# Rework of the attention phase's software pipeline: filler budgeting, the lag of the value matmuls, stage windows, finer pauses in the close and router stages, and buffering of the transposed queries

A Trainium2 kernel in Tile, reviewed for correctness before it was run.

## The reference

~~~python
import numpy as np
import jax
import jax.numpy as jnp
def _softmax(x, axis=-1):
    return jax.nn.softmax(x, axis=axis)
def _gelu(x):
    return jax.nn.gelu(x, approximate=True)
def _silu(x):
    return jax.nn.silu(x)
def _sigmoid(x):
    return jax.nn.sigmoid(x)
def _layernorm(x, axis=-1, eps=1e-05):
    m = jnp.mean(x, axis=axis, keepdims=True)
    v = jnp.var(x, axis=axis, keepdims=True)
    return (x - m) / jnp.sqrt(v + eps)
def _scatter_add(tgt, idx, src, axis=0):
    return tgt.at[idx].add(src)
def _segment_sum(src, seg, n):
    return jax.ops.segment_sum(src, seg, n)
kernel_name = 'mk_xattn_ffn_d1_seqx_r4_061976'
def setup_inputs(seed: int=0):
    np.random.seed(seed)
    _w = jnp.asarray
    def _rec_inputs():
        import jax
        import jax.numpy as jnp
        _rk = jax.random.key(seed)
        x = 7.22e-05 + 1 * jax.random.normal(jax.random.fold_in(_rk, 1), (8, 256, 512), jnp.float32)
        _lenS = 256 - jax.random.randint(jax.random.fold_in(_rk, 7), (8,), 0, max(1, 256 // 4) + 1, jnp.int32)
        _lenS2 = 256 - jax.random.randint(jax.random.fold_in(_rk, 8), (8,), 0, max(1, 256 // 4) + 1, jnp.int32)
        _ctx_2048P = jax.random.normal(jax.random.fold_in(_rk, 11), (8, 16, 512), jnp.float32)
        _ctx_2048c = jax.random.dirichlet(jax.random.fold_in(_rk, 511), 0.3 * jnp.ones((16,), jnp.float32), (8, 256))
        _ctx_2048t = jnp.einsum('bsk,bkd->bsd', _ctx_2048c, _ctx_2048P)
        _ctx_2048t = _ctx_2048t * jax.lax.rsqrt(jnp.mean(jnp.square(_ctx_2048t)) + 1e-12) * 0.953939
        ctx_2048 = 4.13588e-05 + 0.999923 * (_ctx_2048t + 0.3 * jax.random.normal(jax.random.fold_in(_rk, 611), (8, 256, 512), jnp.float32))
        return (x, ctx_2048)
    x, ctx_2048 = _rec_inputs()
    def _L0_xattn_setup():
        import jax, jax.numpy as jnp
        import numpy as np
        import math
        EMBED = 512
        HEADS = 32
        GROUPS = 8
        GROUP_HEADS = HEADS // GROUPS
        HEAD_DIM = EMBED // HEADS
        B, S = (4, 256)
        key = jax.random.key(seed)
        ks = jax.random.split(key, 8)
        sc = 0.02
        return {'q': jax.random.normal(ks[0], (B, S, EMBED), jnp.float32), 'k': jax.random.normal(ks[1], (B, S, EMBED), jnp.float32), 'v': jax.random.normal(ks[2], (B, S, EMBED), jnp.float32), 'Wq': jax.random.normal(ks[3], (EMBED, EMBED), jnp.float32) * sc, 'Wk': jax.random.normal(ks[4], (GROUPS * HEAD_DIM, EMBED), jnp.float32) * sc, 'Wv': jax.random.normal(ks[5], (GROUPS * HEAD_DIM, EMBED), jnp.float32) * sc, 'Wfc': jax.random.normal(ks[6], (EMBED, EMBED), jnp.float32) * sc, 'bfc': jnp.zeros((EMBED,), jnp.float32)}
    _L0_xattn_all = _L0_xattn_setup()
    _L0_xattn_in = {k: v for k, v in _L0_xattn_all.items() if k in ('Wq', 'Wk', 'Wv', 'Wfc', 'bfc')}
    del _L0_xattn_all
    def _L0_ffn_setup():
        import jax, jax.numpy as jnp
        import numpy as np
        N_EXPERTS = 8
        TOP_K = 2
        N_GROUP = 4
        TOPK_GROUP = 2
        ROUTED_SCALE = 1.0
        def _group_limited_topk(scores):
            T, N = scores.shape
            E = N // N_GROUP
            group_scores = scores.reshape(T, N_GROUP, E).max(axis=-1)
            _, gidx = jax.lax.top_k(group_scores, TOPK_GROUP)
            gmask = jax.nn.one_hot(gidx, N_GROUP, dtype=scores.dtype).sum(1)
            smask = jnp.repeat(gmask, E, axis=1)
            masked = jnp.where(smask > 0, scores, jnp.zeros((), scores.dtype))
            topk_w, topk_i = jax.lax.top_k(masked, TOP_K)
            return (topk_w, topk_i)
        key = jax.random.key(seed)
        ks = jax.random.split(key, 8)
        B, S, H, F, FS, N = (2, 256, 512, 352, 704, N_EXPERTS)
        std = jnp.float32(0.02)
        return {'hidden_states': jax.random.normal(ks[0], (B, S, H), jnp.float32), 'gate_weight': jax.random.normal(ks[1], (N, H), jnp.float32) * std, 'gate_w': jax.random.normal(ks[2], (N, F, H), jnp.float32) * std, 'up_w': jax.random.normal(ks[3], (N, F, H), jnp.float32) * std, 'down_w': jax.random.normal(ks[4], (N, H, F), jnp.float32) * std, 'sh_gate_w': jax.random.normal(ks[5], (FS, H), jnp.float32) * std, 'sh_up_w': jax.random.normal(ks[6], (FS, H), jnp.float32) * std, 'sh_down_w': jax.random.normal(ks[7], (H, FS), jnp.float32) * std}
    _L0_ffn_all = _L0_ffn_setup()
    _L0_ffn_in = {k: v for k, v in _L0_ffn_all.items() if k in ('gate_weight', 'gate_w', 'up_w', 'down_w', 'sh_gate_w', 'sh_up_w', 'sh_down_w')}
    del _L0_ffn_all
    return {'x': x, 'ctx_2048': ctx_2048, 'L0_xattn_Wq': _L0_xattn_in['Wq'], 'L0_xattn_Wk': _L0_xattn_in['Wk'], 'L0_xattn_Wv': _L0_xattn_in['Wv'], 'L0_xattn_Wfc': _L0_xattn_in['Wfc'], 'L0_xattn_bfc': _L0_xattn_in['bfc'], 'L0_ffn_gate_weight': _L0_ffn_in['gate_weight'], 'L0_ffn_gate_w': _L0_ffn_in['gate_w'], 'L0_ffn_up_w': _L0_ffn_in['up_w'], 'L0_ffn_down_w': _L0_ffn_in['down_w'], 'L0_ffn_sh_gate_w': _L0_ffn_in['sh_gate_w'], 'L0_ffn_sh_up_w': _L0_ffn_in['sh_up_w'], 'L0_ffn_sh_down_w': _L0_ffn_in['sh_down_w']}
def reference(x, ctx_2048, L0_xattn_Wq, L0_xattn_Wk, L0_xattn_Wv, L0_xattn_Wfc, L0_xattn_bfc, L0_ffn_gate_weight, L0_ffn_gate_w, L0_ffn_up_w, L0_ffn_down_w, L0_ffn_sh_gate_w, L0_ffn_sh_up_w, L0_ffn_sh_down_w):
    import jax
    import jax.numpy as jnp
    def _L0_xattn_ref(q, k, v, Wq, Wk, Wv, Wfc, bfc):
        import jax, jax.numpy as jnp
        import numpy as np
        import math
        EMBED = 512
        HEADS = 32
        GROUPS = 8
        GROUP_HEADS = HEADS // GROUPS
        HEAD_DIM = EMBED // HEADS
        B, S = (4, 256)
        N, S_, _ = q.shape
        qh = (q @ Wq.T).reshape(N, S_, HEADS, HEAD_DIM).transpose(0, 2, 1, 3)
        kh = (k @ Wk.T).reshape(N, S_, GROUPS, HEAD_DIM).transpose(0, 2, 1, 3)
        vh = (v @ Wv.T).reshape(N, S_, GROUPS, HEAD_DIM).transpose(0, 2, 1, 3)
        kh = jnp.repeat(kh, GROUP_HEADS, axis=1)
        vh = jnp.repeat(vh, GROUP_HEADS, axis=1)
        score = jnp.einsum('bhqd,bhkd->bhqk', qh, kh) / math.sqrt(HEAD_DIM)
        attn = jax.nn.softmax(score, axis=-1)
        out = jnp.einsum('bhqk,bhkd->bhqd', attn, vh)
        out = out.transpose(0, 2, 1, 3).reshape(N, S_, EMBED)
        return out @ Wfc.T + bfc
    def _L0_ffn_ref(hidden_states, gate_weight, gate_w, up_w, down_w, sh_gate_w, sh_up_w, sh_down_w):
        import jax, jax.numpy as jnp
        import numpy as np
        N_EXPERTS = 8
        TOP_K = 2
        N_GROUP = 4
        TOPK_GROUP = 2
        ROUTED_SCALE = 1.0
        def _group_limited_topk(scores):
            T, N = scores.shape
            E = N // N_GROUP
            group_scores = scores.reshape(T, N_GROUP, E).max(axis=-1)
            _, gidx = jax.lax.top_k(group_scores, TOPK_GROUP)
            gmask = jax.nn.one_hot(gidx, N_GROUP, dtype=scores.dtype).sum(1)
            smask = jnp.repeat(gmask, E, axis=1)
            masked = jnp.where(smask > 0, scores, jnp.zeros((), scores.dtype))
            topk_w, topk_i = jax.lax.top_k(masked, TOP_K)
            return (topk_w, topk_i)
        B, S, H = hidden_states.shape
        h = hidden_states.reshape(-1, H)
        logits = h.astype(jnp.float32) @ gate_weight.astype(jnp.float32).T
        scores = jax.nn.softmax(logits, axis=-1)
        topk_w, topk_i = _group_limited_topk(scores)
        topk_w = (topk_w * ROUTED_SCALE).astype(h.dtype)
        wmat = (jax.nn.one_hot(topk_i, N_EXPERTS, dtype=topk_w.dtype) * topk_w[..., None]).sum(axis=1)
        g = jnp.einsum('th,nfh->ntf', h, gate_w)
        u = jnp.einsum('th,nfh->ntf', h, up_w)
        e = jnp.einsum('ntf,nhf->nth', jax.nn.silu(g) * u, down_w)
        routed = jnp.einsum('nth,tn->th', e, wmat)
        sg = h @ sh_gate_w.T
        su = h @ sh_up_w.T
        shared = jax.nn.silu(sg) * su @ sh_down_w.T
        return (routed + shared).reshape(B, S, H)
    x = x + _L0_xattn_ref(_layernorm(x, axis=-1), ctx_2048, ctx_2048, L0_xattn_Wq, L0_xattn_Wk, L0_xattn_Wv, L0_xattn_Wfc, L0_xattn_bfc)
    x = x + _L0_ffn_ref(_layernorm(x, axis=-1), L0_ffn_gate_weight, L0_ffn_gate_w, L0_ffn_up_w, L0_ffn_down_w, L0_ffn_sh_gate_w, L0_ffn_sh_up_w, L0_ffn_sh_down_w)
    return x
_drawn_inputs = setup_inputs
def setup_inputs(seed=0):
    import zlib
    import numpy as np
    out = dict(_drawn_inputs(seed))
    spreads = {'L0_xattn_bfc': (0.0, 0.1)}
    factors = {'L0_xattn_Wq': 7.54,
     'L0_xattn_Wk': 7.594,
     'L0_ffn_gate_weight': 5.648,
     'L0_ffn_gate_w': 4.899,
     'L0_ffn_up_w': 4.799,
     'L0_ffn_down_w': 4.803,
     'L0_ffn_sh_gate_w': 4.299,
     'L0_ffn_sh_up_w': 4.216,
     'L0_ffn_sh_down_w': 4.208}
    for name, (base, spread) in spreads.items():
        noise = np.random.default_rng([zlib.crc32(name.encode()), seed]).standard_normal(out[name].shape)
        drawn = base * np.exp(spread * noise) if base else spread * noise
        out[name] = jnp.asarray(drawn.astype(out[name].dtype))
    for name, factor in factors.items():
        out[name] = (out[name] * factor).astype(out[name].dtype)
    return out
~~~

## The kernel before

This version passed the check below.

~~~python
from contextlib import ExitStack
import concourse.bass as bass
import concourse.tile as tile
from concourse import mybir
from concourse.masks import make_identity
from concourse._compat import with_exitstack
F32 = mybir.dt.float32
I32 = mybir.dt.int32
ENG = mybir.EngineType
AF = mybir.ActivationFunctionType
ALU = mybir.AluOpType
AX = mybir.AxisListType
P = 128
B, S, D = 8, 256, 512
NT = B * S
NTT = NT // P
NC = D // P
QC = S // P
H, KVH, HD = 32, 8, 16
GH = H // KVH
NG = KVH // 4
KA = HD + 1
N_EXP, F = 8, 352
FS = 704
N_SH = FS // F
FCH = [(0, 128), (128, 128), (256, 96)]
TB = 512
NTB = NT // TB
TOP_K = 2
S_R = NT + P
N_TILE = TOP_K * NT // P - 1 + N_EXP
W = 528
W_ID = D + N_EXP
EPS = 1e-5
PSUM = bass.MemoryType.PSUM
PAUSE = 0.01, False
LAG = 4
UNITS = 8
LEAD = 0.02
@with_exitstack
def xattn_ffn(
    ctx: ExitStack,
    tc: tile.TileContext,
    x: bass.AP,
    ctxT: bass.AP,
    wq: bass.AP,
    wkv: bass.AP,
    wfc: bass.AP,
    bfc: bass.AP,
    wgate: bass.AP,
    wsg: bass.AP,
    wsd: bass.AP,
    wgu: bass.AP,
    wd: bass.AP,
    out: bass.AP,
):
    nc = tc.nc
    ctx.enter_context(tc.manual_schedule(engines={ENG.PE, ENG.Activation, ENG.DVE, ENG.SP}))
    keep = ctx.enter_context(tc.tile_pool(name="keep", bufs=1))
    dram = ctx.enter_context(tc.tile_pool(name="dram", bufs=1, space=bass.MemoryType.DRAM))
    ps_m = ctx.enter_context(tc.tile_pool(name="ps_m", bufs=3, space=PSUM))
    right = ctx.enter_context(ExitStack())
    left = ctx.enter_context(ExitStack())
    ident = keep.tile([P, P], F32, name="ident")
    make_identity(nc, ident)
    t_exp = keep.tile([P, N_TILE], I32, name="t_exp")
    t_row = keep.tile([P, N_TILE], I32, name="t_row")
    t_one = keep.tile([P, N_TILE, N_EXP], F32, name="t_one")
    rows = dram.tile([N_EXP * S_R + P, W], F32, name="rows")
    feed = Shared(right, tc, ps_m, wsg, wsd, out)
    tail = attention(
        left, tc, ps_m, feed, x, ctxT, wq, wkv, wfc, bfc, wgate, out, ident,
        rows, t_exp, t_row, t_one,
    )
    left.close()
    routed(ctx, tc, ps_m, wgu, wd, ident, rows, t_exp, t_row, t_one, out, tail, right)
class Shared:
    TOTAL = (6 * 2 + 2 * 3) * 1.72
    def __init__(self, ph, tc, ps_m, wsg, wsd, out):
        self.nc, self.ps_m, self.wsg, self.wsd, self.out = tc.nc, ps_m, wsg, wsd, out
        wp = ph.enter_context(tc.tile_pool(name="wsh", bufs=1, side="right"))
        self.sums = ph.enter_context(tc.tile_pool(name="sums", bufs=2, side="right"))
        self.act = ph.enter_context(tc.tile_pool(name="act", bufs=1, side="right"))
        self.work = ph.enter_context(tc.tile_pool(name="sg", bufs=2, side="right"))
        self.gu = [
            [wp.tile([P, NC, F], F32, name=f"{n}{e}") for n in ("gate", "up")] for e in range(N_SH)
        ]
        self.down = [wp.tile([P, len(FCH), D], F32, name=f"wsd{e}") for e in range(N_SH)]
        self.hT, self.acc = {}, {}
    def load(self):
        nc = self.nc
        for e in range(N_SH):
            for k in range(2):
                nc.sync.dma_start(self.gu[e][k], self.wsg[e, :, k])
        for e in range(N_SH):
            nc.sync.dma_start(self.down[e], self.wsd[e])
    def pieces(self, b):
        nc, ps_m = self.nc, self.ps_m
        hT = self.hT.pop(b)
        act = self.act.tile([P, N_SH, len(FCH), S], F32, tag="act", name=f"act{b}")
        for e in range(N_SH):
            for fc, (f0, fn) in enumerate(FCH):
                ps = ps_m.tile([P, 2, S], F32, tag="m", name=f"gu{b}_{e}_{fc}")
                for i in range(2):
                    for c in range(NC):
                        nc.tensor.matmul(
                            ps[:fn, i],
                            lhsT=self.gu[e][i][:, c, f0 : f0 + fn],
                            rhs=hT[:, c],
                            start=(c == 0),
                            stop=(c == NC - 1),
                        )
                    if i == 0:
                        yield 1.72, True
                sg = self.work.tile([P, S], F32, tag="sg", name=f"sg{b}_{e}_{fc}")
                nc.scalar.activation(sg[:fn], ps[:fn, 0], AF.Tanh, scale=0.5)
                nc.vector.scalar_tensor_tensor(
                    sg[:fn], sg[:fn], 1.0, ps[:fn, 0], ALU.add, ALU.mult
                )
                nc.vector.scalar_tensor_tensor(
                    act[:fn, e, fc], sg[:fn], 0.5, ps[:fn, 1], ALU.mult, ALU.mult
                )
                yield 1.72, False
        acc = self.acc.pop(b)
        for q in range(QC):
            ps = ps_m.tile([P, D], F32, tag="m", name=f"o{b}_{q}")
            for e in range(N_SH):
                for fc, (_, fn) in enumerate(FCH):
                    nc.tensor.matmul(
                        ps,
                        lhsT=act[:fn, e, fc, q * P : (q + 1) * P],
                        rhs=self.down[e][:fn, fc],
                        start=(e == 0 and fc == 0),
                        stop=(e == N_SH - 1 and fc == len(FCH) - 1),
                    )
                    if (e, fc) in ((0, 1), (1, 0)):
                        yield 1.72, True
            nc.vector.tensor_add(acc[q], ps, acc[q])
            t0 = (b * QC + q) * P
            nc.sync.dma_start(self.out[t0 : t0 + P, :], acc[q])
            yield 1.72, False
class Stage:
    def __init__(self, pieces, total, start, due):
        self.pieces, self.total, self.start, self.due = pieces, total, start, due
        self.cost, self.over, self.open = 0.0, False, False
    def step(self):
        piece = next(self.pieces, None)
        if piece is None:
            self.over, self.open = True, False
            return 0.0
        cost, self.open = piece
        self.cost += cost
        return cost
    def ahead(self, now):
        return self.cost / self.total - (now - self.start) / (self.due - self.start)
class Others:
    def __init__(self):
        self.stages, self.last, self.credit = [], None, 0.0
    def add(self, *stage):
        s = Stage(*stage)
        self.stages.append(s)
        return s
    def step(self, s):
        if self.last and self.last.open:
            s = self.last
        self.credit -= s.step()
        self.last = s
        if s.over:
            self.stages.remove(s)
    def fill(self, now, amount):
        self.credit = min(self.credit, 0.0) + amount
        while self.credit > 0:
            some = [s for s in self.stages if s.start <= now and s.ahead(now) < LEAD]
            if not some:
                break
            some = [s for s in some if s is not self.last] or some
            self.step(min(some, key=lambda s: s.ahead(now)))
    def finish(self, s):
        while not s.over:
            self.step(s)
    def finish_due(self, now):
        for s in [s for s in self.stages if s.due <= now]:
            self.finish(s)
class Copies:
    def __init__(self, nc):
        self.by = {"ACT": nc.scalar.copy, "DVE": nc.vector.tensor_copy}
        self.free = "ACT"
    def __call__(self, dst, src):
        self.by[self.free](dst, src)
def routed(ctx, tc, ps_m, wgu, wd, ident, rows, t_exp, t_row, t_one, out, tail, right):
    nc = tc.nc
    weights = ctx.enter_context(tc.tile_pool(name="weights", bufs=1, reuse_waits="tile"))
    early = ctx.enter_context(tc.tile_pool(name="early", bufs=2, reuse_waits="tile"))
    ps_g = ctx.enter_context(tc.tile_pool(name="ps_g", bufs=2, space=PSUM, reuse_waits="tile"))
    ps_y = ctx.enter_context(tc.tile_pool(name="ps_y", bufs=1, space=PSUM, reuse_waits="tile"))
    wgu_all = weights.tile([P, N_EXP, NC, 2 * F], F32, name="wgu_all")
    wd_all = weights.tile([P, N_EXP, len(FCH), D], F32, name="wd_all")
    because = "worked out on the chip, at most N_EXP - 1 and N_EXP * S_R"
    def value(table, i, engine, top):
        return nc.values_load(
            table[0:1, i : i + 1],
            engines=(engine,),
            min_val=0,
            max_val=top,
            skip_runtime_bounds_check_because=because,
        )
    def up_weights(e):
        nc.sync.dma_start(wgu_all[:, e], wgu[e])
    def down_weights(e):
        nc.sync.dma_start(wd_all[:, e], wd[e])
    xs, xTs, acts, aTs, exps, w1s, ids = {}, {}, {}, {}, {}, {}, {}
    def load(i):
        first = value(t_row, i, ENG.SP, N_EXP * S_R)
        xs[i] = early.tile([P, W], F32, tag="xs", bufs=3, name=f"xs{i}")
        nc.sync.dma_start(xs[i], rows[bass.ds(first, P), :])
    def turn(i):
        row = xs.pop(i)
        ps = ps_m.tile([P, NC, P], F32, tag="m", name=f"rx{i}")
        for c in range(NC):
            nc.tensor.transpose(ps[:, c], row[:, c * P : (c + 1) * P], ident)
        xTs[i] = early.tile([P, NC, P], F32, tag="xT", name=f"rxT{i}")
        nc.scalar.copy(xTs[i], ps)
        wt = early.tile([P, N_EXP], F32, tag="wt", name=f"rw{i}")
        nc.vector.tensor_mul(wt, row[:, D : D + N_EXP], t_one[:, i])
        w1s[i] = early.tile([P, 1], F32, tag="w1", bufs=5, name=f"rw1_{i}")
        nc.vector.tensor_reduce(w1s[i], wt, AX.X, ALU.add)
        ids[i] = early.tile([P, 1], I32, tag="id", bufs=6, name=f"rid{i}")
        nc.vector.tensor_copy(ids[i], row[:, W_ID : W_ID + 1].bitcast(I32))
    def up(i):
        e = exps[i] = value(t_exp, i, ENG.PE, min(i, N_EXP - 1))
        seen = wgu_all[:, : min(i + 1, N_EXP)]
        gu = [ps_g.tile([P, F], F32, tag=f"g{k}", name=f"rg{i}_{k}") for k in range(2)]
        xT = xTs.pop(i)
        for k in range(2):
            for c in range(NC):
                w = seen[:, bass.ds(e, 1), c, k * F : (k + 1) * F]
                nc.tensor.matmul(
                    gu[k],
                    lhsT=xT[:, c],
                    rhs=w.rearrange("p o f -> p (o f)"),
                    start=(c == 0),
                    stop=(c == NC - 1),
                )
        sg = work.tile([P, F], F32, tag="sg", name=f"rsg{i}")
        nc.scalar.activation(sg, gu[0], AF.Silu)
        acts[i] = work.tile([P, F], F32, tag="act", name=f"ract{i}")
        nc.vector.tensor_mul(acts[i], gu[1], sg)
    def turn_act(i):
        a = acts.pop(i)
        ps = ps_m.tile([P, len(FCH), P], F32, tag="m", name=f"ra{i}")
        for fc, (f0, fn) in enumerate(FCH):
            nc.tensor.transpose(ps[:fn, fc], a[:, f0 : f0 + fn], ident)
        aT = aTs[i] = work.tile([P, len(FCH), P], F32, tag="aT", name=f"raT{i}")
        nc.vector.tensor_copy(aT[:, :2], ps[:, :2])
        nc.vector.tensor_copy(aT[: FCH[2][1], 2], ps[: FCH[2][1], 2])
    def down(i):
        e = exps.pop(i)
        seen = wd_all[:, : min(i + 1, N_EXP)]
        o = ps_y.tile([P, D], F32, tag="y", name=f"ro{i}")
        aT = aTs.pop(i)
        for fc, (_, fn) in enumerate(FCH):
            w = seen[:fn, bass.ds(e, 1), fc]
            nc.tensor.matmul(
                o,
                lhsT=aT[:fn, fc],
                rhs=w.rearrange("p o d -> p (o d)"),
                start=(fc == 0),
                stop=(fc == len(FCH) - 1),
            )
        y = work.tile([P, D], F32, tag="y", bufs=3, name=f"ry{i}")
        nc.vector.tensor_scalar(y, o, w1s.pop(i), None, ALU.mult)
        nc.gpsimd.indirect_dma_start(
            out=out,
            out_offset=bass.IndirectOffsetOnAxis(ap=ids.pop(i), axis=0),
            in_=y,
            in_offset=None,
            compute_op=ALU.add,
        )
    up_weights(0)
    up_weights(1)
    for _ in range(2):
        tail.step()
    load(0)
    load(1)
    down_weights(0)
    down_weights(1)
    up_weights(2)
    down_weights(2)
    while tail.cost < 0.8 * tail.total:
        tail.step()
    turn(0)
    while not tail.over:
        tail.step()
    right.close()
    work = ctx.enter_context(
        tc.tile_pool(name="rwork", bufs=2, side="right", reuse_waits="tile")
    )
    for i in range(N_TILE + 2):
        if i + 2 < N_TILE:
            load(i + 2)
        if i + 3 < N_EXP:
            up_weights(i + 3)
            down_weights(i + 3)
        if i + 1 < N_TILE:
            turn(i + 1)
        if i < N_TILE:
            up(i)
        if 0 <= i - 2:
            down(i - 2)
        if 0 <= i - 1 < N_TILE:
            turn_act(i - 1)
def attention(
    ph, tc, ps_m, feed, x, ctxT, wq, wkv, wfc, bfc, wgate, out, ident,
    rows, t_exp, t_row, t_one,
):
    nc = tc.nc
    cp = ph.enter_context(tc.tile_pool(name="aconst", bufs=1))
    p1 = ph.enter_context(tc.tile_pool(name="p1", bufs=1))
    p2 = ph.enter_context(tc.tile_pool(name="p2", bufs=2))
    p3 = ph.enter_context(tc.tile_pool(name="p3", bufs=3))
    small = ph.enter_context(tc.tile_pool(name="small", bufs=2))
    late = ph.enter_context(tc.tile_pool(name="late", bufs=1))
    ps_s = ph.enter_context(tc.tile_pool(name="ps_s", bufs=1, space=PSUM))
    ps_av = ph.enter_context(tc.tile_pool(name="ps_av", bufs=1, space=PSUM))
    nc.scalar.preload_act_table_set("exp_and_others")
    before = late.tile([P, P], F32, name="before")
    ones = late.tile([P, P], F32, name="ones")
    nc.gpsimd.memset(ones, 1.0)
    nc.gpsimd.affine_select(
        out=before,
        in_=ones,
        compare_op=ALU.is_gt,
        fill=0.0,
        base=0,
        pattern=[[1, P]],
        channel_multiplier=-1,
    )
    numbers = late.tile([P, N_EXP + NTT], I32, name="numbers")
    nc.gpsimd.iota(numbers[:, :N_EXP], pattern=[[S_R, N_EXP]], base=0, channel_multiplier=0)
    nc.gpsimd.iota(numbers[:, N_EXP:], pattern=[[P, NTT]], base=0, channel_multiplier=1)
    number_f = late.tile([P, 1], F32, name="number_f")
    nc.vector.tensor_copy(number_f, numbers[:, N_EXP : N_EXP + 1])
    first = late.tile([P, N_EXP], F32, name="first")
    nc.vector.tensor_copy(first, numbers[:, :N_EXP])
    count = late.tile([P, N_EXP], F32, name="count")
    nc.gpsimd.memset(count, 0.0)
    empty = late.tile([P, W], F32, name="empty")
    nc.gpsimd.memset(empty, 0.0)
    nc.gpsimd.iota(
        empty[:, W_ID : W_ID + 1].bitcast(I32), pattern=[[0, 1]], base=NT, channel_multiplier=1
    )
    mhalf = late.tile([P, QC], F32, name="mhalf")
    nc.gpsimd.memset(mhalf, -0.5)
    lower = late.tile([P, N_EXP, N_EXP], F32, name="lower")
    nc.gpsimd.memset(lower, 1.0)
    nc.gpsimd.affine_select(
        out=lower,
        in_=lower,
        compare_op=ALU.is_gt,
        fill=0.0,
        base=0,
        pattern=[[1, N_EXP], [-1, N_EXP]],
        channel_multiplier=0,
    )
    nm = [cp.tile([P, NG, GH, P], F32, name=f"nm{qc}") for qc in range(QC)]
    for t in nm:
        nc.gpsimd.memset(t, 0.0)
    vs = [cp.tile([P, QC, KVH, 32], F32, name=f"v{i}") for i in range(3)]
    for t in vs:
        nc.gpsimd.memset(t, 1.0)
    qtok = [cp.tile([P, NG * GH, 4, 32], F32, name=f"qtok{qc}") for qc in range(QC)]
    for t in qtok:
        nc.gpsimd.memset(t, 0.0)
    ktok = cp.tile([P, QC, KVH, 32], F32, name="ktok")
    nc.gpsimd.memset(ktok, 1.0)
    def load_tiles(pool, b, key, bufs):
        tiles = []
        for q in range(QC):
            t = pool.tile([P, D], F32, tag=f"{key}{q}", bufs=bufs, name=f"{key}{b}_{q}")
            nc.sync.dma_start(t, x[(b * QC + q) * P : (b * QC + q + 1) * P, :])
            tiles.append(t)
        return tiles
    def load_batch(b):
        xt = load_tiles(p2, b, "x", 1)
        cT = p2.tile([P, NC, S], F32, tag="cT", name=f"cT{b}")
        nc.sync.dma_start(cT, ctxT[b])
        return xt, cT
    loaded = {0: load_batch(0)}
    wkv_sb = cp.tile([P, NC, 2 * KVH * HD], F32, name="wkv_sb")
    nc.sync.dma_start(wkv_sb, wkv)
    wq_sb = cp.tile([P, NC, D], F32, name="wq_sb")
    nc.sync.dma_start(wq_sb, wq)
    loaded[1] = load_batch(1)
    bfc_sb = cp.tile([P, D], F32, name="bfc_sb")
    nc.sync.dma_start(bfc_sb, bfc.partition_broadcast(P))
    wg_sb = cp.tile([P, NC, N_EXP], F32, name="wg_sb")
    nc.sync.dma_start(wg_sb, wgate)
    wfc_sb = cp.tile([P, NC, D], F32, name="wfc_sb")
    nc.sync.dma_start(wfc_sb, wfc)
    nc.sync.dma_start(out[NT:, :], empty[:, :D])
    nc.sync.dma_start(rows[N_EXP * S_R :, :], empty)
    def moments(mv, tile_, q, key):
        st = small.tile([P, 6], F32, tag="st", name=f"st{key}_{q}")
        nc.vector.bn_stats(st, tile_)
        nc.vector.bn_aggr(mv[:, q], st)
    def normalised(tiles, mv, b, key, width, bufs):
        rstd = small.tile([P, QC], F32, tag=f"rstd{key}", name=f"rstd{key}{b}")
        nc.vector.tensor_scalar(rstd, mv[:, :, 1], EPS, None, ALU.add)
        nc.gpsimd.tensor_tensor(rstd, rstd, mhalf, ALU.pow)
        normed = []
        for q in range(QC):
            n = small.tile([P, width], F32, tag=f"row{key}", bufs=bufs, name=f"ln{key}{b}_{q}")
            nc.vector.tensor_scalar(
                n[:, :D], tiles[q], mv[:, q, 0:1], rstd[:, q : q + 1], ALU.subtract, ALU.mult
            )
            normed.append(n)
        return normed
    def transposed(row, dst, name):
        ps = ps_m.tile([P, NC, P], F32, tag="m", name=name)
        for c in range(NC):
            nc.tensor.transpose(ps[:, c], row[:, c * P : (c + 1) * P], ident)
        copy(dst, ps)
    copy = Copies(nc)
    qTs, kTs, os_, to_route = {}, {}, {}, {}
    def project(b):
        xt, cT = loaded.pop(b)
        mv = small.tile([P, QC, 2], F32, tag="mva", name=f"mva{b}")
        for q in range(QC):
            moments(mv, xt[q], q, f"a{b}")
        normed = normalised(xt, mv, b, "a", D, 2)
        v = vs[b % 3]
        ps = ps_m.tile([P, QC, 2, KVH, HD], F32, tag="m", name=f"pkv{b}")
        for kc in range(QC):
            for c in range(NC):
                nc.tensor.matmul(
                    ps[:, kc].rearrange("p o g d -> p (o g d)"),
                    lhsT=cT[:, c, kc * P : (kc + 1) * P],
                    rhs=wkv_sb[:, c],
                    start=(c == 0),
                    stop=(c == NC - 1),
                )
            if kc == 0:
                yield 1.72, True
        copy(ktok[:, :, :, 1:KA], ps[:, :, 0])
        copy(v[:, :, :, :HD], ps[:, :, 1])
        yield 1.72, False
        xT = p1.tile([P, NC, S], F32, tag="xT", name=f"xT{b}")
        for q in range(QC):
            transposed(normed[q], xT[:, :, q * P : (q + 1) * P], f"tx{b}_{q}")
            yield 0.44, False
        kT = p3.tile([P, NG, S], F32, tag="kT", name=f"kT{b}")
        kTs[b] = kT
        ps = ps_m.tile([P, NG, S], F32, tag="m", name=f"tk{b}")
        for G in range(NG):
            for kc in range(QC):
                nc.tensor.transpose(
                    ps[:, G, kc * P : (kc + 1) * P],
                    ktok[:, kc, 4 * G : 4 * G + 4].rearrange("p r d -> p (r d)"),
                    ident,
                )
        copy(kT, ps)
        yield 0.44, False
        for qc in range(QC):
            ps = ps_m.tile([P, NG * GH * 4, HD], F32, tag="m", name=f"pq{b}_{qc}")
            for c in range(NC):
                nc.tensor.matmul(
                    ps.rearrange("p h d -> p (h d)"),
                    lhsT=xT[:, c, qc * P : (qc + 1) * P],
                    rhs=wq_sb[:, c],
                    start=(c == 0),
                    stop=(c == NC - 1),
                )
                if c == 1:
                    yield 1.72, True
            to = qtok[qc].rearrange("p g r d -> p (g r) d")
            copy(to[:, :, 1:KA], ps)
            yield 1.72, False
        qT = p3.tile([P, NG, GH, S], F32, tag="qT", bufs=2, name=f"qT{b}")
        qTs[b] = qT
        for qc in range(QC):
            for G in range(NG):
                ps = ps_m.tile([P, GH, P], F32, tag="m", name=f"tq{b}_{qc}_{G}")
                for j in range(GH):
                    nc.tensor.transpose(
                        ps[:, j], qtok[qc][:, G * GH + j].rearrange("p r d -> p (r d)"), ident
                    )
                copy(qT[:, G, :, qc * P : (qc + 1) * P], ps)
                yield 0.44, False
    def unit(k):
        b, k = divmod(k, UNITS)
        G, k = divmod(k, UNITS // NG)
        return b, G, k // QC * 2, k % QC
    def maxima(k):
        b, G, j0, qc = unit(k)
        qT, kT = qTs[b], kTs[b]
        ps = ps_s.tile([P, 4, 2, S], F32, tag="s", name=f"s1_{b}_{G}_{qc}_{j0}")
        for j in range(2):
            for r in range(4):
                band = slice(32 * r, 32 * r + KA)
                nc.tensor.matmul(
                    ps[:, r, j],
                    lhsT=qT[band, G, j0 + j, qc * P : (qc + 1) * P],
                    rhs=kT[band, G],
                    start=True,
                    stop=True,
                )
        to = nm[qc][:, G, j0 : j0 + 2].rearrange("p j (r x) -> p r j x", x=32)
        nc.vector.tensor_reduce(to[:, :, :, 0], ps, AX.X, ALU.max, negate=True)
    def place(k):
        b, G, j0, _ = unit(k)
        ps = ps_m.tile([P, 2, S], F32, tag="m", name=f"tn{b}_{G}_{j0}")
        for j in range(2):
            for qc in range(QC):
                nc.tensor.transpose(ps[:, j, qc * P : (qc + 1) * P], nm[qc][:, G, j0 + j], ident)
        nc.vector.tensor_add(qTs[b][:, G, j0 : j0 + 2], ps, qTs[b][:, G, j0 : j0 + 2])
    def weights(k):
        b, G, j0, kc = unit(k)
        if k % UNITS == 0:
            os_[b] = [
                p2.tile([P, D], F32, tag=f"o{qc}", name=f"o{b}_{qc}") for qc in range(QC)
            ]
        qT, kT = qTs[b], kTs[b]
        ps = ps_s.tile([P, 4, 2, S], F32, tag="s", name=f"s2_{b}_{G}_{kc}_{j0}")
        for r in range(4):
            band = slice(32 * r, 32 * r + KA)
            nc.tensor.matmul(
                ps[:, r],
                lhsT=kT[band, G, kc * P : (kc + 1) * P],
                rhs=qT[band, G, j0 : j0 + 2],
                start=True,
                stop=True,
            )
        ex = p2.tile([P, 4, 2, S], F32, tag="ex", name=f"ex{b}_{G}_{kc}_{j0}")
        nc.scalar.activation(ex, ps, AF.Exp, scale=HD**-0.5)
        return ex
    avs = {}
    def values(k, ex):
        b, G, j0, kc = unit(k)
        if kc == 0:
            avs[k] = ps_av.tile([P, 2, S], F32, tag="av", name=f"av{b}_{G}_{j0}")
        av = avs[k - kc]
        for r in range(4):
            nc.tensor.matmul(
                av[32 * r : 32 * r + 32],
                lhsT=vs[b % 3][:, kc, 4 * G + r],
                rhs=ex[:, r],
                start=(kc == 0),
                stop=(kc == QC - 1),
            )
        if kc == QC - 1:
            sb = avs[k] = p2.tile([P, 2, S], F32, tag="avs", name=f"avs{b}_{G}_{j0}")
            nc.scalar.copy(sb, av)
    def divide(k):
        b, G, j0, _ = unit(k)
        sb = avs.pop(k)
        ps = ps_m.tile([P, QC, 2, 4, 32], F32, tag="m", name=f"to{b}_{G}_{j0}")
        for qc in range(QC):
            for j in range(2):
                nc.tensor.transpose(
                    ps[:, qc, j].rearrange("p r d -> p (r d)"),
                    sb[:, j, qc * P : (qc + 1) * P],
                    ident,
                )
        rec = small.tile([P, QC, 2, 4, 1], F32, tag="rec", name=f"rec{b}_{G}_{j0}")
        nc.vector.reciprocal(rec, ps[:, :, :, :, HD : HD + 1])
        half = D // NG
        for qc in range(QC):
            to = os_[b][qc][:, G * half : (G + 1) * half].rearrange(
                "p (r j d) -> p j r d", r=4, j=GH
            )
            nc.vector.tensor_mul(
                to[:, j0 : j0 + 2],
                ps[:, qc, :, :, :HD],
                rec[:, qc].to_broadcast([P, 2, 4, HD]),
            )
    def close(b):
        acc = feed.acc[b] = load_tiles(feed.sums, b, "acc", 2)
        for q in range(QC):
            nc.gpsimd.tensor_add(acc[q], acc[q], bfc_sb)
        o = os_.pop(b)
        oTs = []
        for qc in range(QC):
            oTs.append(p2.tile([P, NC, P], F32, tag="oT", name=f"oT{b}_{qc}"))
            transposed(o[qc], oTs[qc], f"too{b}_{qc}")
            yield 0.44, False
        mv = small.tile([P, QC, 2], F32, tag="mvf", name=f"mvf{b}")
        for qc in range(QC):
            ps = ps_m.tile([P, D], F32, tag="m", name=f"fc{b}_{qc}")
            for c in range(NC):
                nc.tensor.matmul(
                    ps,
                    lhsT=oTs[qc][:, c],
                    rhs=wfc_sb[:, c],
                    start=(c == 0),
                    stop=(c == NC - 1),
                )
                if c == 1:
                    yield 1.72, True
            nc.vector.tensor_add(acc[qc], ps, acc[qc])
            moments(mv, acc[qc], qc, f"f{b}")
            yield 1.72, False
        n_rows = normalised(acc, mv, b, "f", W, 4)
        for _ in range(2):
            yield PAUSE
        hT = feed.hT[b] = feed.sums.tile([P, NC, S], F32, tag="hT", name=f"hT{b}")
        for qc, n in enumerate(n_rows):
            yield PAUSE
            yield PAUSE
            transposed(n, hT[:, :, qc * P : (qc + 1) * P], f"th{b}_{qc}")
        to_route[b] = hT, n_rows
        yield 0.9, False
    def ranks(s, n, name):
        shape = [P, QC, n, n]
        mine, other = s.unsqueeze(3).to_broadcast(shape), s.unsqueeze(2).to_broadcast(shape)
        gt = small.tile(shape, F32, tag=f"gt{n}", bufs=2, name=f"gt{name}")
        nc.vector.tensor_tensor(gt, other, mine, ALU.is_gt)
        eq = small.tile(shape, F32, tag=f"eq{n}", bufs=2, name=f"eq{name}")
        nc.vector.tensor_tensor(eq, other, mine, ALU.is_equal)
        nc.vector.tensor_mul(eq, eq, lower[:, :n, :n].unsqueeze(1).to_broadcast(shape))
        nc.vector.tensor_add(gt, gt, eq)
        rank = small.tile([P, QC, n], F32, tag=f"rank{n}", bufs=2, name=f"rank{name}")
        nc.vector.tensor_reduce(rank, gt, AX.X, ALU.add)
        return rank
    def router(b):
        hT, n_rows = to_route.pop(b)
        ps = ps_m.tile([P, QC, N_EXP], F32, tag="m", name=f"lg{b}")
        for qc in range(QC):
            for c in range(NC):
                nc.tensor.matmul(
                    ps[:, qc],
                    lhsT=hT[:, c, qc * P : (qc + 1) * P],
                    rhs=wg_sb[:, c],
                    start=(c == 0),
                    stop=(c == NC - 1),
                )
        shape = [P, QC, N_EXP]
        top = small.tile([P, QC, 1], F32, tag="top", name=f"top{b}")
        nc.vector.tensor_reduce(top, ps, AX.X, ALU.max)
        s = small.tile(shape, F32, tag="score", name=f"score{b}")
        nc.vector.tensor_tensor(s, ps, top.to_broadcast(shape), ALU.subtract)
        nc.scalar.activation(s, s, AF.Exp)
        total = small.tile([P, QC, 1], F32, tag="total", name=f"total{b}")
        nc.vector.tensor_reduce(total, s, AX.X, ALU.add)
        nc.vector.reciprocal(total, total)
        nc.vector.tensor_mul(s, s, total.to_broadcast(shape))
        pairs = s.rearrange("p q (g e) -> p q g e", e=2)
        best = small.tile([P, QC, 4], F32, tag="best", name=f"best{b}")
        nc.vector.tensor_reduce(best, pairs, AX.X, ALU.max)
        gr = ranks(best, 4, f"g{b}")
        gm = small.tile([P, QC, 4], F32, tag="gm", name=f"gm{b}")
        nc.vector.tensor_scalar(gm, gr, 2.0, None, ALU.is_lt)
        nc.vector.tensor_mul(pairs, pairs, gm.unsqueeze(3).to_broadcast([P, QC, 4, 2]))
        er = ranks(s, N_EXP, f"e{b}")
        sel = small.tile(shape, F32, tag="sel", name=f"sel{b}")
        nc.vector.tensor_scalar(sel, er, float(TOP_K), None, ALU.is_lt)
        nc.vector.tensor_mul(s, s, sel)
        yield 0.9, False
        for _ in range(3):
            yield PAUSE
        pos = ps_m.tile([P, 2, QC, N_EXP], F32, tag="m", name=f"pos{b}")
        flat = sel.rearrange("p q e -> p (q e)")
        for k, m in enumerate((before, ones)):
            nc.tensor.matmul(
                pos[:, k].rearrange("p q e -> p (q e)"), lhsT=m, rhs=flat, start=True, stop=True
            )
        place = small.tile(shape, F32, tag="place", name=f"place{b}")
        for qc in range(QC):
            nc.vector.tensor_add(place[:, qc], count, first)
            nc.vector.tensor_add(place[:, qc], place[:, qc], pos[:, 0, qc])
            nc.vector.tensor_add(count, count, pos[:, 1, qc])
        for qc in range(QC):
            tt = b * QC + qc
            nc.vector.tensor_copy(n_rows[qc][:, D : D + N_EXP], s[:, qc])
            nc.gpsimd.tensor_copy(
                n_rows[qc][:, W_ID : W_ID + 1].bitcast(I32),
                numbers[:, N_EXP + tt : N_EXP + tt + 1],
            )
            nc.gpsimd.memset(n_rows[qc][:, W_ID + 1 :], 0.0)
        for k in range(TOP_K):
            mine = small.tile(shape, F32, tag="mine", name=f"mine{b}_{k}")
            nc.vector.scalar_tensor_tensor(mine, er, float(k), place, ALU.is_equal, ALU.mult)
            at = small.tile([P, QC, 1], F32, tag="at", name=f"at{b}_{k}")
            nc.vector.tensor_reduce(at, mine, AX.X, ALU.add)
            idx = small.tile([P, QC, 1], I32, tag="idx", bufs=4, name=f"idx{b}_{k}")
            nc.vector.tensor_copy(idx, at)
            for qc in range(QC):
                send(n_rows[qc], idx[:, qc])
        yield 0.9, False
    def send(row, idx):
        dma = nc.gpsimd.indirect_dma_start(
            out=rows,
            out_offset=bass.IndirectOffsetOnAxis(ap=idx, axis=0),
            in_=row,
            in_offset=None,
        ).ins
        tc.declare_no_dep(dma, group="rows", reason="no two of them write the same row")
        tc.add_to_no_dep_group("rows", dma)
    def plan():
        n16 = late.tile([P, NTT], F32, name="n16")
        nc.vector.tensor_copy(n16, numbers[:, N_EXP:])
        nc.vector.tensor_scalar(n16, n16, n16[:, 0:1], None, ALU.subtract)
        behind = late.tile([P, N_EXP], F32, name="behind")
        nc.vector.tensor_add(behind, count, first)
        nc.vector.tensor_scalar(behind, behind, number_f[:, 0:1], None, ALU.add)
        b_idx = late.tile([P, N_EXP, 1], I32, name="b_idx")
        nc.vector.tensor_copy(b_idx[:, :, 0], behind)
        for e in range(N_EXP):
            send(empty, b_idx[:, e])
        shape = [P, N_EXP, NTT]
        more = late.tile(shape, F32, name="more")
        nc.vector.tensor_tensor(
            more,
            count.unsqueeze(2).to_broadcast(shape),
            n16.unsqueeze(1).to_broadcast(shape),
            ALU.is_gt,
        )
        tiles = late.tile([P, N_EXP], F32, name="tiles")
        nc.vector.tensor_reduce(tiles, more, AX.X, ALU.add)
        nc.vector.tensor_scalar(tiles, tiles, 1.0, None, ALU.max)
        shape = [P, N_EXP, N_EXP]
        upto = late.tile(shape, F32, name="upto")
        nc.vector.tensor_mul(upto, lower, tiles.unsqueeze(1).to_broadcast(shape))
        start = late.tile([P, N_EXP], F32, name="start")
        nc.vector.tensor_reduce(start, upto, AX.X, ALU.add)
        end = late.tile([P, N_EXP], F32, name="end")
        nc.vector.tensor_add(end, start, tiles)
        nt_i = late.tile([P, N_TILE], I32, name="nt_i")
        nc.gpsimd.iota(nt_i, pattern=[[1, N_TILE]], base=0, channel_multiplier=0)
        n_t = late.tile([P, N_TILE], F32, name="n_t")
        nc.vector.tensor_copy(n_t, nt_i)
        shape = [P, N_TILE, N_EXP]
        mine = n_t.unsqueeze(2).to_broadcast(shape)
        here = late.tile(shape, F32, name="here")
        nc.vector.tensor_tensor(here, mine, end.unsqueeze(1).to_broadcast(shape), ALU.is_ge)
        e_t = late.tile([P, N_TILE], F32, name="e_t")
        nc.vector.tensor_reduce(e_t, here, AX.X, ALU.add)
        nc.vector.tensor_tensor(t_one, mine, start.unsqueeze(1).to_broadcast(shape), ALU.is_ge)
        nc.vector.tensor_sub(t_one, t_one, here)
        base = late.tile([P, N_EXP], F32, name="base")
        nc.vector.scalar_tensor_tensor(base, start, float(-P), first, ALU.mult, ALU.add)
        nc.vector.tensor_mul(here, t_one, base.unsqueeze(1).to_broadcast(shape))
        row = late.tile([P, N_TILE], F32, name="row")
        nc.vector.tensor_reduce(row, here, AX.X, ALU.add)
        nc.vector.scalar_tensor_tensor(row, n_t, float(P), row, ALU.mult, ALU.add)
        no = late.tile([P, N_TILE], F32, name="no")
        nc.vector.tensor_scalar(no, e_t, N_EXP - 0.5, None, ALU.is_gt)
        rest = late.tile([P, N_TILE], F32, name="rest")
        nc.vector.tensor_scalar(rest, row, -1.0, float(N_EXP * S_R), ALU.mult, ALU.add)
        nc.vector.tensor_mul(rest, rest, no)
        nc.vector.tensor_add(row, row, rest)
        nc.vector.tensor_copy(t_row, row)
        nc.vector.tensor_sub(e_t, e_t, no)
        nc.vector.tensor_copy(t_exp, e_t)
    PROJECT = 6 * 1.72 + 7 * 0.44
    CLOSE = 2 * (0.44 + 2 * 1.72) + 0.9
    ROUTER = 2 * 0.9
    others = Others()
    for _ in project(0):
        pass
    for b in range(1, B):
        others.add(project(b), PROJECT, UNITS * b - 3 * LAG, UNITS * b - LAG)
    for b in range(B - 1):
        end = UNITS * (b + 1)
        others.add(close(b), CLOSE, end + 0.4, end + 3.6)
        rt = others.add(router(b), ROUTER, end + 4, end + 8)
        sh = others.add(feed.pieces(b), feed.TOTAL, end + 5, end + 13)
    amount = 7.6
    n = B * UNITS
    for k in range(-LAG, n):
        if k % UNITS == UNITS - 1 and (k + 17) // UNITS < B:
            b = (k + 17) // UNITS
            loaded[b] = load_batch(b)
        if k == 0:
            feed.load()
        others.finish_due(k)
        copy.free = "ACT"
        if k + LAG < n:
            maxima(k + LAG)
            others.fill(k, 0.6 * amount if k >= 0 else amount)
        copy.free = "DVE"
        if k >= 0:
            ex = weights(k)
        if k + LAG < n and k % QC == QC - 1:
            place(k + LAG)
        if k > 0 and k % QC == 0:
            divide(k - 1)
        if k >= 0:
            others.fill(k + 0.4, 0.4 * amount if k + LAG < n else amount)
            values(k, ex)
    copy.free = "ACT"
    divide(n - 1)
    for cost, _ in close(B - 1):
        others.fill(n + 100, 1.72 if (cost, _) == PAUSE else 0.8)
    others.finish(rt)
    last = Stage(feed.pieces(B - 1), feed.TOTAL, 0, 1)
    for _ in router(B - 1):
        if sh.over:
            last.step()
        else:
            others.fill(n + 100, 1.72)
    plan()
    others.finish(sh)
    return last
def kernel(**inputs):
    import numpy as np
    import concourse.bacc as bacc
    from concourse.bass_utils import run_bass_kernel_spmd
    a = {k: np.asarray(v) for k, v in inputs.items()}
    def chunked(w):
        return w.T.reshape(NC, P, -1).transpose(1, 0, 2)
    def up(w):
        return w.reshape(-1, F, D).transpose(0, 2, 1).reshape(-1, NC, P, F).transpose(0, 2, 1, 3)
    def down(w):
        t = np.zeros((w.shape[0], len(FCH) * P, D), w.dtype)
        t[:, :F] = w
        return t.reshape(-1, len(FCH), P, D).transpose(0, 2, 1, 3)
    arrays = {
        "x": a["x"].reshape(NT, D),
        "ctxT": a["ctx_2048"].transpose(0, 2, 1).reshape(B, NC, P, S).transpose(0, 2, 1, 3),
        "wq": chunked(a["L0_xattn_Wq"])
        .reshape(P, NC, NG, 4, GH, HD)
        .transpose(0, 1, 2, 4, 3, 5)
        .reshape(P, NC, D),
        "wkv": np.concatenate([chunked(a["L0_xattn_Wk"]), chunked(a["L0_xattn_Wv"])], axis=2),
        "wfc": chunked(a["L0_xattn_Wfc"]),
        "bfc": a["L0_xattn_bfc"],
        "wgate": chunked(a["L0_ffn_gate_weight"]),
        "wsg": np.stack([up(a["L0_ffn_sh_gate_w"]), up(a["L0_ffn_sh_up_w"])], axis=2),
        "wsd": down(a["L0_ffn_sh_down_w"].T.reshape(N_SH, F, D)),
        "wgu": np.concatenate([up(a["L0_ffn_gate_w"]), up(a["L0_ffn_up_w"])], axis=3),
        "wd": down(a["L0_ffn_down_w"].transpose(0, 2, 1)),
    }
    arrays = {k: np.ascontiguousarray(v) for k, v in arrays.items()}
    nc = bacc.Bacc("TRN2", target_bir_lowering=False, num_devices=1)
    args = [nc.dram_tensor(k, v.shape, F32, kind="ExternalInput").ap() for k, v in arrays.items()]
    args.append(nc.dram_tensor("y", (NT + P, D), F32, kind="ExternalOutput").ap())
    with tile.TileContext(nc) as tc:
        xattn_ffn(tc, *args)
    r = run_bass_kernel_spmd(nc, [arrays], core_ids=[0])
    return r.results[0]["y"][:NT].reshape(B, S, D)
~~~

## The change

The change keeps PE, ACT and DVE from waiting on one another during attention. `values` now runs one unit behind `weights`, so its matmuls find their exponentials finished, and `divide` moves to match. The filler replaces its running credit with a least and a most amount of work per call. The router and close stages are cut into smaller pieces so that long vector chains hide behind other work, and a third `qT` buffer lets a projection run early.

~~~diff
--- before.py
+++ after.py
@@ -35,9 +35,8 @@
 PSUM = bass.MemoryType.PSUM
 PAUSE = 0.01, False
 LAG = 4
 UNITS = 8
-LEAD = 0.02
 @with_exitstack
 def xattn_ffn(
     ctx: ExitStack,
     tc: tile.TileContext,
@@ -154,28 +153,32 @@
     def ahead(self, now):
         return self.cost / self.total - (now - self.start) / (self.due - self.start)
 class Others:
     def __init__(self):
-        self.stages, self.last, self.credit = [], None, 0.0
+        self.stages, self.last = [], None
     def add(self, *stage):
         s = Stage(*stage)
         self.stages.append(s)
         return s
     def step(self, s):
         if self.last and self.last.open:
             s = self.last
-        self.credit -= s.step()
+        cost = s.step()
         self.last = s
         if s.over:
             self.stages.remove(s)
-    def fill(self, now, amount):
-        self.credit = min(self.credit, 0.0) + amount
-        while self.credit > 0:
-            some = [s for s in self.stages if s.start <= now and s.ahead(now) < LEAD]
+        return cost
+    def fill(self, now, least, most):
+        done = 0.0
+        while done < most:
+            some = [s for s in self.stages if s.start <= now]
+            some = [s for s in some if s is not self.last] or some
             if not some:
                 break
-            some = [s for s in some if s is not self.last] or some
-            self.step(min(some, key=lambda s: s.ahead(now)))
+            s = min(some, key=lambda s: s.ahead(now))
+            if done >= least and s.ahead(now) > 0:
+                break
+            done += self.step(s)
     def finish(self, s):
         while not s.over:
             self.step(s)
     def finish_due(self, now):
@@ -474,9 +477,9 @@
                     yield 1.72, True
             to = qtok[qc].rearrange("p g r d -> p (g r) d")
             copy(to[:, :, 1:KA], ps)
             yield 1.72, False
-        qT = p3.tile([P, NG, GH, S], F32, tag="qT", bufs=2, name=f"qT{b}")
+        qT = p3.tile([P, NG, GH, S], F32, tag="qT", name=f"qT{b}")
         qTs[b] = qT
         for qc in range(QC):
             for G in range(NG):
                 ps = ps_m.tile([P, GH, P], F32, tag="m", name=f"tq{b}_{qc}_{G}")
@@ -578,8 +581,9 @@
         for q in range(QC):
             nc.gpsimd.tensor_add(acc[q], acc[q], bfc_sb)
         o = os_.pop(b)
         oTs = []
+        yield PAUSE
         for qc in range(QC):
             oTs.append(p2.tile([P, NC, P], F32, tag="oT", name=f"oT{b}_{qc}"))
             transposed(o[qc], oTs[qc], f"too{b}_{qc}")
             yield 0.44, False
@@ -599,9 +603,9 @@
             nc.vector.tensor_add(acc[qc], ps, acc[qc])
             moments(mv, acc[qc], qc, f"f{b}")
             yield 1.72, False
         n_rows = normalised(acc, mv, b, "f", W, 4)
-        for _ in range(2):
+        for _ in range(3):
             yield PAUSE
         hT = feed.hT[b] = feed.sums.tile([P, NC, S], F32, tag="hT", name=f"hT{b}")
         for qc, n in enumerate(n_rows):
             yield PAUSE
@@ -638,25 +642,29 @@
         nc.vector.tensor_reduce(top, ps, AX.X, ALU.max)
         s = small.tile(shape, F32, tag="score", name=f"score{b}")
         nc.vector.tensor_tensor(s, ps, top.to_broadcast(shape), ALU.subtract)
         nc.scalar.activation(s, s, AF.Exp)
+        yield 0.9, False
+        yield PAUSE
         total = small.tile([P, QC, 1], F32, tag="total", name=f"total{b}")
         nc.vector.tensor_reduce(total, s, AX.X, ALU.add)
         nc.vector.reciprocal(total, total)
         nc.vector.tensor_mul(s, s, total.to_broadcast(shape))
         pairs = s.rearrange("p q (g e) -> p q g e", e=2)
         best = small.tile([P, QC, 4], F32, tag="best", name=f"best{b}")
         nc.vector.tensor_reduce(best, pairs, AX.X, ALU.max)
+        yield PAUSE
         gr = ranks(best, 4, f"g{b}")
+        yield PAUSE
         gm = small.tile([P, QC, 4], F32, tag="gm", name=f"gm{b}")
         nc.vector.tensor_scalar(gm, gr, 2.0, None, ALU.is_lt)
         nc.vector.tensor_mul(pairs, pairs, gm.unsqueeze(3).to_broadcast([P, QC, 4, 2]))
+        yield PAUSE
         er = ranks(s, N_EXP, f"e{b}")
         sel = small.tile(shape, F32, tag="sel", name=f"sel{b}")
         nc.vector.tensor_scalar(sel, er, float(TOP_K), None, ALU.is_lt)
         nc.vector.tensor_mul(s, s, sel)
-        yield 0.9, False
-        for _ in range(3):
+        for _ in range(2):
             yield PAUSE
         pos = ps_m.tile([P, 2, QC, N_EXP], F32, tag="m", name=f"pos{b}")
         flat = sel.rearrange("p q e -> p (q e)")
         for k, m in enumerate((before, ones)):
@@ -667,8 +675,9 @@
         for qc in range(QC):
             nc.vector.tensor_add(place[:, qc], count, first)
             nc.vector.tensor_add(place[:, qc], place[:, qc], pos[:, 0, qc])
             nc.vector.tensor_add(count, count, pos[:, 1, qc])
+        yield 0.9, False
         for qc in range(QC):
             tt = b * QC + qc
             nc.vector.tensor_copy(n_rows[qc][:, D : D + N_EXP], s[:, qc])
             nc.gpsimd.tensor_copy(
@@ -684,9 +693,9 @@
             idx = small.tile([P, QC, 1], I32, tag="idx", bufs=4, name=f"idx{b}_{k}")
             nc.vector.tensor_copy(idx, at)
             for qc in range(QC):
                 send(n_rows[qc], idx[:, qc])
-        yield 0.9, False
+            yield PAUSE
     def send(row, idx):
         dma = nc.gpsimd.indirect_dma_start(
             out=rows,
             out_offset=bass.IndirectOffsetOnAxis(ap=idx, axis=0),
@@ -760,13 +769,12 @@
     for b in range(1, B):
         others.add(project(b), PROJECT, UNITS * b - 3 * LAG, UNITS * b - LAG)
     for b in range(B - 1):
         end = UNITS * (b + 1)
-        others.add(close(b), CLOSE, end + 0.4, end + 3.6)
-        rt = others.add(router(b), ROUTER, end + 4, end + 8)
-        sh = others.add(feed.pieces(b), feed.TOTAL, end + 5, end + 13)
-    amount = 7.6
-    n = B * UNITS
+        others.add(close(b), CLOSE, end + 1.4, end + 4.4)
+        rt = others.add(router(b), ROUTER, end + 5, end + 11)
+        sh = others.add(feed.pieces(b), feed.TOTAL, end + 5.5, end + 13.5)
+    n, ex = B * UNITS, {}
     for k in range(-LAG, n):
         if k % UNITS == UNITS - 1 and (k + 17) // UNITS < B:
             b = (k + 17) // UNITS
             loaded[b] = load_batch(b)
@@ -775,30 +783,32 @@
         others.finish_due(k)
         copy.free = "ACT"
         if k + LAG < n:
             maxima(k + LAG)
-            others.fill(k, 0.6 * amount if k >= 0 else amount)
+            others.fill(k, 2.2, 4.6)
         copy.free = "DVE"
         if k >= 0:
-            ex = weights(k)
+            ex[k] = weights(k)
         if k + LAG < n and k % QC == QC - 1:
             place(k + LAG)
-        if k > 0 and k % QC == 0:
-            divide(k - 1)
+        if k > 1 and k % QC == 1:
+            divide(k - 2)
+        if k > 0:
+            values(k - 1, ex.pop(k - 1))
         if k >= 0:
-            others.fill(k + 0.4, 0.4 * amount if k + LAG < n else amount)
-            values(k, ex)
+            others.fill(k + 0.4, 1.0, 3.4 if k + LAG < n else 6.0)
+    values(n - 1, ex.pop(n - 1))
     copy.free = "ACT"
     divide(n - 1)
     for cost, _ in close(B - 1):
-        others.fill(n + 100, 1.72 if (cost, _) == PAUSE else 0.8)
+        others.fill(n + 100, 1.0 if (cost, _) == PAUSE else 0.5, 1.0)
     others.finish(rt)
     last = Stage(feed.pieces(B - 1), feed.TOTAL, 0, 1)
     for _ in router(B - 1):
         if sh.over:
             last.step()
         else:
-            others.fill(n + 100, 1.72)
+            others.fill(n + 100, 1.0, 1.0)
     plan()
     others.finish(sh)
     return last
 def kernel(**inputs):
~~~

## The check

The check is the build for the chip, then a run in the instruction-level simulator with its race detector on. The run must end, and the outputs must be finite and agree with the reference within bounds. The ways it can end:

A. it passes
B. a data race: two accesses to the same memory (SBUF, PSUM or DRAM) that nothing orders, a PSUM bank conflict among them
C. a semaphore race: a wait that different increments can meet, or an increment or clear that is not ordered with a wait and can change what the wait sees
D. deadlock or hang: instructions wait on each other for ever, whether the build finds the cycle, the simulator stops, or the run times out
E. NaN or inf turns up in an output or on the way
F. wrong values: finite, but they differ from the reference by more than the check allows
G. a read of memory that was never written or still holds another tile's data, or an access out of bounds
H. the build refuses the kernel: no space, an operand or instruction that the hardware rules do not allow, or a check of the builder such as low-precision accumulation
I. the chip stops the program with an error

## The review, before the run

PE, ACT, DVE and SP issue in emission order under `manual_schedule`. The main danger is therefore an instruction that waits for a slot which only later-emitted code releases.

**PSUM slots, tag "m", 3 buffers.** `place(k + LAG)` and `divide(k - 2)` now both fall on odd k, between two fills. If `fill(k, ...)` ends on an open piece, that tile plus these two make exactly three. The next fill's first step goes to the open stage through `if self.last and self.last.open`. It cannot break before that step, because `done` is 0 and `least` is positive. No fourth tile is needed while the first is open.

In the tail, `close(B - 1)` can hold one open tile. A fill capped at 1.0 then takes at most two more (a 0.9 router piece, then one shared half). An already open shared piece is continued first and that step costs 1.72, which ends that fill. Three is enough there too.

**Other PSUM.** `ps_s` (4 banks) and `ps_av` (1) plus `ps_m` (3) make 8. `maxima` and `weights` alternate in `ps_s` with their readers emitted at once. `av` opens at odd k and is copied out in the following trip, before the next `av`.

**`ex`, `avs`, `os_`.** `weights(k)` takes the `ex` slot of unit k-2, whose reader `values(k-2)` was emitted in trip k-1; two buffers suffice. `divide(k - 2)` follows `values(k - 2)` by one trip. Units 1 to 61 are divided at k = 3 to 63, and 63 after the loop. The last divide of a batch is at k = end+1, before the fill at end+1.4 where `close` may first start. The `os_` rows are therefore complete.

**`qT`, `kT`, `vs`.** `project(b)` starts no earlier than 8b-12. With two `qT` buffers, an early projection could wait on `weights` of batch b-2, emitted up to 8b-9: a cycle. With three it needs batch b-3, last read at 8b-17. `kT` has the same count. `vs[b % 3]` was last read by `values` at trip 8b-16.

**`x`, one buffer.** `load_batch(b)` is emitted at 8b-17. `project(b-1)` opens at 8b-20 and reads `x` in its first piece. With `finish_due` clearing late stages, it is among the two least-advanced stages well before then.

**Stage order.** `close` is due at end+4.4 and finished at k = end+5, before `router` (end+5) and `pieces` (end+5.5). `pieces(b)` is finished at end+14, before `pieces(b+1)` can use the single `act` buffer. `acc` and `hT` of batch b-2 are released by end-2 of batch b, and router rows (4 buffers) earlier still. `others.finish(rt)` keeps `count` ordered.

**New router yields.** `lg` is fully read before the first yield, and `pos` is fully read before the new 0.9 yield. Everything held across a pause is a `small` tile used once per router, or with enough buffers.

**SBUF space, the place that deserves the least trust.** The third `qT` adds 8192 bytes per partition. With 32-byte padding the attention side is:
- constants 47232, `p1` 4096, `p2` 45056, `p3` 30720, `small` 16704, `late` 6848, together 150656;
- plus `keep` 2080 and the right side 59392, giving 212128.

The Trainium skill's SBUF page gives about 208 KiB usable, which is 212992. That leaves 864 bytes for framework constants. The routed phase, unchanged and already passing, needs 211584 by the same count, so the peak rises only 544 bytes above a proven one.

**Races.** Tile tracks every tile involved. The `rows` no-dependence group has the same members and disjoint rows. `reuse_waits="tile"` covers the shifted overlap of `early` with `small` and `late`.

**Numerics and names.** Operands, start/stop flags and formulas are unchanged. `LEAD`, `amount` and `credit` have no remaining uses, and every `fill` call has three arguments.

Chances: A 0.80, B 0.02, C 0.01, D 0.06, E 0.005, F 0.01, G 0.015, H 0.075, I 0.005.
Forecast: A

## The result

The version passed the check.

## An earlier try

An earlier version of this change deadlocked:

~~~text
DeadlockException: Deadlock detected!
Tile x4_0_1069 (needed by I-1070, InstDMACopy from kernel.py::383) is waiting for a slot of tag 'x0' of pool 'p2' (bufs=1); all of that tag's slots are held by x3_0_678.
Tile qT2_640 (needed by I-646, InstTensorCopy from kernel.py::192) is waiting for a slot of tag 'qT' of pool 'p3' (bufs=2); all of that tag's slots are held by qT0_235, qT1_369.
Tile tq2_1_1_672 (needed by I-673, InstMatmult from kernel.py::487) is waiting for a slot of tag 'm' of pool 'ps_m' (bufs=3); all of that tag's slots are held by tq2_0_0_641, tq2_0_1_647, tq2_1_0_666.
If the tiles on a line above must be live at the same time, raise bufs= for their tag or give some of them another tag.
  line 847, in kernel: with tile.TileContext(nc) as tc:
~~~

From that version to this one:

~~~diff
--- before.py
+++ after.py
@@ -478,7 +478,7 @@
             to = qtok[qc].rearrange("p g r d -> p (g r) d")
             copy(to[:, :, 1:KA], ps)
             yield 1.72, False
-        qT = p3.tile([P, NG, GH, S], F32, tag="qT", bufs=2, name=f"qT{b}")
+        qT = p3.tile([P, NG, GH, S], F32, tag="qT", name=f"qT{b}")
         qTs[b] = qT
         for qc in range(QC):
             for G in range(NG):
~~~

## Which parts matter

Each of these was run through the same check:

- the change without its part at lines 39 to 158 (from `LEAD = 0.02`) of the kernel before: passed the check
- the change without its part at lines 582 to 642 (from `for qc in range(QC):`) of the kernel before: passed the check

## Why

**The place that decided it: the `qT` slots.** The engines under `manual_schedule` issue in the order of the code. The old `fill` picked a stage only while `s.ahead(now) < LEAD`. By that pacing, `project(2)` (window 4 to 12) reached its first `qT` write near k = 11. The new `fill` does at least `least` as long as a started stage has work left, even for a stage that is ahead of its window.

Counting the steps of `project(2)` under the new rule gives this:
- trip 4 does pieces worth 3.44, then 1.32;
- trip 5 does 3.44, then 1.72;
- trip 6 starts with 1.72 and then makes the first two `qT` copies in `fill(k, 2.2, 4.6)`, and the other two groups in the second fill.

So `qT2` is first written in trip 6. The last reader of `qT0` is `weights(7)`, in trip 7.

The earlier try differed only in `bufs=2` on that tag, and it deadlocked exactly there. The tool's numbers fit the count. From `tq2_0_1_647`, four transposes, a copy, the seven items of `weights(6)` and the six of `values(5)` lead to `tq2_1_0_666`. `x3_0_678`, loaded at the start of trip 7, follows directly after the last piece.

In code order the cycle is:
1. The copy I-646 (on ACT, by `copy.free = "ACT"`) waits for a `qT` slot held by `qT0`.
2. The later I-673, a transpose on PE, waits for a slot of tag `m`. One of those slots is held by `tq2_0_0_641`, which I-646 must read.
3. The still later matmuls of `weights(7)`, which would free `qT0`, stand behind I-673 on PE.

The `x4` line follows from this: `x3` is read by `project(3)`, which comes later than the stuck point.

With the pool's default of three, `qT` of batch b needs the slot of batch b-3. Its last reader is `weights(8b-17)`, and `project(b)` opens at 8b-12. The holder's release therefore always precedes the waiter in code order. `kT` has the same three slots and the same count.

**The lagged `values`.** `weights(k)` takes the `ex` slot of unit k-2, and `values(k - 1, ex.pop(k - 1))` in the trip before has already emitted that unit's reader. `ps_av` has one slot. The `av` of an odd unit is copied out in `values` one trip before the next even unit opens a new one.

**`divide` against `close`.** A batch's last unit is end-1, so `divide(k - 2)` handles it in trip end+1. `close` pops `os_[b]` in its first step and opens at `end + 1.4`, a fill placed after that divide. With the old start of `end + 0.4`, `os_[b]` would have been popped before the last divide looks it up, and building the kernel would raise a Python error (not run).

**Finer pieces.** Tiles that the router allocates and holds over its new pauses sit in `small`, and both its PSUM tiles are fully read before the next yield. The change without its part at lines 582 to 642 (the added pauses in `close` and the first two router yields) also passed, so those yields are not needed for passing. The change without its part at lines 39 to 158 passed too. It only restores `LEAD` and `credit`, which nothing reads any more.

**Numerics.** The order of accumulation within each matmul group and all formulas are unchanged.

**Not settled.** No run isolates the new `fill`, the lag of `values`, or the later router yields. The margin of SBUF space is shown only as sufficient.

## On a chip

The simulator pass says nothing of whether the new order is faster on a chip; nothing shown measures that. The Trainium skill's PSUM page says two engines on one bank and quadrant at once raise an error on hardware, so the new interleaving still relies on the semaphores that order each bank, which a chip run has yet to exercise.

## The review in hindsight

The review was right, and the step that decided it was "With two `qT` buffers, an early projection could wait on `weights` of batch b-2, emitted up to 8b-9: a cycle. With three it needs batch b-3, last read at 8b-17." The earlier try failed in just that way, with b = 2 and the last reader in trip 7. Comparing the earliest possible write with the last emitted read closed the suspicion.

Two limits remain. It called the cycle possible and did not step `fill` through to show that `project(2)` really gets there by trip 6. It also left the `x` buffer at "well before then" without counting the trip in which `project(b-1)` takes its first step. Its least trusted place, SBUF space, turned out sufficient, though its byte count is confirmed only to that extent.

## What to carry to other kernels

When a change lets work run earlier in an in-order schedule, recount the slots of every tag that work writes first: place the earliest possible first write of the new tile and the last read of the tile it replaces in code order. A slot count that was enough under the old pacing can become a deadlock without any change at the allocation itself. Read such a deadlock message by finding which later instruction would free the slot and what stands in front of it on its engine; the other lines of the message may only be consequences.
